# A change to a kernel

A Trainium2 kernel in raw Bass for eight cores. Each change is traced through the code before it is run; then its result is given, and at the end why.

## The inputs

The reference program's inputs, by name, type and shape, before any split over the cores:

~~~text
x: float32 [4, 64, 64, 128]
L0_conv_kernel_f: float32 [1, 1, 128, 16]
L0_conv_kernel_g: float32 [1, 1, 128, 16]
L0_conv_kernel_h: float32 [1, 1, 128, 128]
L0_conv_gamma: float32 [1]
L1_conv_gamma: float32 [1]
L2_conv_ln1_g: float32 [128]
L2_conv_ln1_b: float32 [128]
L2_conv_qkv_w: float32 [128, 384]
L2_conv_qkv_b: float32 [384]
L2_conv_rpb: float32 [4, 13, 13]
L2_conv_proj_w: float32 [128, 128]
L2_conv_proj_b: float32 [128]
L2_conv_ln2_g: float32 [128]
L2_conv_ln2_b: float32 [128]
L2_conv_fc1_w: float32 [128, 512]
L2_conv_fc1_b: float32 [512]
L2_conv_fc2_w: float32 [512, 128]
L2_conv_fc2_b: float32 [128]
L3_conv_W1: float32 [3, 3, 128, 128]
L3_conv_b1: float32 [128]
L3_conv_W2: float32 [3, 3, 128, 256]
L3_conv_b2: float32 [256]
L3_conv_Wq: float32 [128, 4]
L3_conv_bq: float32 [4]
L3_conv_Wk: float32 [128, 4]
L3_conv_bk: float32 [4]
L3_conv_Wv: float32 [128, 16]
L3_conv_bv: float32 [16]
L3_conv_W3: float32 [128, 128]
L3_conv_b3: float32 [128]
~~~

## The kernel

This version passes the check below. Parts that the changes do not touch are left out, as marked.

~~~python
from contextlib import ExitStack
import numpy as np
import concourse.bass as bass
import concourse.mybir as mybir
F32 = mybir.dt.float32
F32R = mybir.dt.float32r
BF16 = mybir.dt.bfloat16
ACT = mybir.ActivationFunctionType
ALU = mybir.AluOpType
AX = mybir.AxisListType
P = 128
BATCH = 4
CORES = 8
HW = 64
C = 128
N = HW * HW
TILES = N // P
CHUNK = 512
CHUNKS = N // CHUNK
# ... lines 20 to 24 left out
    def ps(self, name, shape, dt=F32):
# ... lines 26 to 50 left out
def column_softmax_attention(nc, x, x_tok, w_fg, w_h, masks, gamma, early):
    RING = 6
# ... lines 53 to 57 left out
    QUARTER = 1024
# ... lines 59 to 61 left out
    with ExitStack() as ctx:
# ... lines 63 to 81 left out
        score_ps = [mem.ps(f"score{i}", [P, QUARTER]) for i in range(2)]
# ... lines 83 to 90 left out
        rounded_ready, stacked = mem.sem("rounded_ready"), mem.sem("stacked")
# ... lines 92 to 96 left out
        exp_ready = mem.sem("exp_ready")
# ... lines 98 to 108 left out
        def _(sp):
# ... lines 110 to 120 left out
            sp.wait_ge(stacked, 2)
            early.load(sp)
        @block.tensor
        def _(pe):
            pe.wait_ge(ident_in, 16)
            def scores(t):
                for q in range(QUARTERS):
                    i = t * QUARTERS + q
                    pe.wait_ge(score_copied, i + 1)
                    for half in range(QUARTER // CHUNK):
                        a, rows = q * QUARTER + half * CHUNK, slice(HALF * half, HALF * half + HALF)
                        mm = pe.matmul(score_ps[i % 2][:, half * CHUNK:(half + 1) * CHUNK],
# ... lines 133 to 135 left out
            def values(pair):
                pe.wait_ge(exp_ready, GROUP * (pair + 1))
# ... lines 138 to 147 left out
            def turn(g):
                pe.wait_ge(x_in[[start <= g < end for start, end in LOADS].index(True)], 32)
# ... lines 150 to 154 left out
            def turn_out(g):
                pe.wait_ge(value_added, (PAIRS - 1) * CHUNKS + g + 5)
                pe.wait_ge(out_step, g + 1)
                for k in range(4):
                    t = 4 * g + k
                    mm = pe.transpose(score_ps[g % 2][:, k * P:(k + 1) * P], value[:, t * P:(t + 1) * P], ident[:, :])
# ... lines 161 to 165 left out
            for g in range(CHUNKS):
                pe.wait_ge(x_copied, g + 1)
                if g >= 2:
                    pe.wait_ge(stacked, 2 * (g - 1))
                for n in range(2):
                    mm = pe.matmul(score_ps[g % 2][:, n * CHUNK:(n + 1) * CHUNK], fg_w[:, n, :], x_ch[:, g * CHUNK:(g + 1) * CHUNK],
# ... lines 172 to 183 left out
            pe.wait_ge(stacked, 2 * CHUNKS)
            for t in range(LEAD_TILES):
                for q, _ in enumerate(scores(t)):
# ... lines 187 to 189 left out
            for pair in range(PAIRS):
                ahead = range(GROUP * pair + LEAD_TILES, min(GROUP * (pair + 1) + LEAD_TILES, TILES))
                steps = (step for t in ahead for step in scores(t))
                for c, _ in enumerate(values(pair)):
# ... lines 194 to 203 left out
        def _(act):
# ... lines 205 to 207 left out
            def round_parts(g):
                act.wait_ge(fg_made, g + 1)
                if g >= DEPTH:
                    act.wait_ge(stacked, 2 * (g - DEPTH + 1))
                act.activation(rounded[:, g % DEPTH, :, :].rearrange("p n c -> p (n c)"), score_ps[g % 2][:, :], ACT.Copy).then_inc(rounded_ready, 1)
# ... lines 213 to 220 left out
            for t in range(TILES):
# ... lines 222 to 226 left out
                act.activation(exps[:, slot, :], exps[:, slot, :], ACT.Exp, bias=neg_max[:, slot:slot + 1],
                               accum_out=total[:, slot:slot + 1]).then_inc(exp_ready, 1)
        @block.vector
        def _(dve):
# ... lines 231 to 235 left out
            def take_quarter(t, q):
                i, slot = t * QUARTERS + q, t % RING
                dve.wait_ge(scored, i + 1)
                dve.tensor_scalar(exps[:, slot, q * QUARTER:(q + 1) * QUARTER], score_ps[i % 2][:, :], 1.0, None,
# ... lines 240 to 244 left out
            def scale_h(t):
                slot = t % RING
                dve.wait_ge(exp_ready, t + 1)
# ... lines 248 to 260 left out
            def stack(g):
                dve.wait_ge(rounded_ready, g + 1)
                dve.sem_inc(waited, 1)
                for n, out in enumerate((f_stack, g_stack)):
                    dve.scalar_tensor_tensor(out[:, g * CHUNK:(g + 1) * CHUNK], rounded[:, g % DEPTH, n, :].bitcast(F32), mask[:, n:n + 1],
                                             score_ps[g % 2][:, n * CHUNK:(n + 1) * CHUNK], ALU.mult, ALU.add).then_inc(stacked, 1)
            for g in range(CHUNKS):
                stack(g)
            def add_residual(g):
                dve.wait_ge(out_turned, g + 1)
                dve.scalar_tensor_tensor(out_tok[:, 4 * g:4 * g + 4, :].rearrange("p t c -> p (t c)"),
                                         score_ps[g % 2][:, 0:CHUNK], gamma_col[:, 0:1],
# ... lines 273 to 293 left out
def cosine_attention(nc, y, y_stored, q_tokens, out_tokens, early, bias, bias_table, bias_in, dense, dense_cleared):
# ... lines 295 to 300 left out
    RING = 5
    PLAIN = 3
    LEAD = 4
    STEPS = IQ * JT
    BANKS = 4
    with ExitStack() as ctx:
# ... lines 307 to 338 left out
        energy_made, exp_ready = mem.sem("energy_made"), mem.sem("exp_ready")
# ... lines 340 to 352 left out
        def exps(i):
            return kept_tile(*divmod(i, JT)) if is_kept(i) else plain[:, PLAIN_STEPS.index(i) % PLAIN, :]
        def split_before(i):
            n = 0 if is_kept(i) else PLAIN_STEPS.index(i)
# ... lines 357 to 364 left out
        works = first_works + [("scale", c) for c in range(IQ)]
        DIAG = 2
        HAT = 3
# ... lines 368 to 382 left out
        def _(pe):
            early.wait(pe)
            pe.wait_ge(ones_ready, 1)
            def energy(i):
# ... lines 387 to 389 left out
                pe.wait_ge(exp_ready, i + 1)
# ... lines 391 to 414 left out
            def begin(work):
                w = works.index(work)
# ... lines 417 to 428 left out
            def scale(c):
                ps = begin(("scale", c))
# ... lines 431 to 437 left out
            for i in range(LEAD):
                energy(i)
            for i in range(STEPS):
                if i + LEAD < STEPS:
                    energy(i + LEAD)
                if i == STEPS - 1:
                    scale(0)
                    scale(1)
                value(i)
            for c in range(2, IQ):
                scale(c)
        @block.scalar
        def _(act):
            act.sem_inc(exp_ready, BANKS)
# ... lines 452 to 454 left out
            def square_tokens(w):
                n = works.index(("turn", w))
# ... lines 457 to 464 left out
            def keep_spread(c):
                n = works.index(("spread", c))
# ... lines 467 to 481 left out
            act.activation(warm[:, :], ones[:, 0:1], ACT.Exp)
            for i in range(STEPS):
# ... lines 484 to 486 left out
                act.activation(exps(i), energy_ps[i % BANKS][:, :], ACT.Exp if direct(i) else ACT.Copy,
                               accum_out=sums[:, jt, iq:iq + 1]).then_inc(exp_ready, 1)
            act.wait_ge(value_step, STEPS + RING)
            for k in range(KT):
                act.activation(out_cols[:, k, (IQ - 1) * CHUNK:], value_ps[k][:, :], ACT.Copy, scale=gamma_col[:, 0:1]).then_inc(value_taken, 1)
        @block.vector
        def _(dve):
# ... lines 494 to 509 left out
            def unit_columns(c):
                cols, first = slice(c * CHUNK, (c + 1) * CHUNK), HAT * c
                dve.wait_ge(length_ready, c + 1)
                if c > 0:
                    dve.wait_ge(hat_step, first)
                dve.tensor_tensor(hat[:, :, :], q_cols[:, :, cols], length[:, c:c + 1, :].to_broadcast([P, KT, CHUNK]),
                                  ALU.mult).then_inc(hat_step, 1)
                dve.wait_ge(hat_step, first + 1)
                dve.tensor_copy(hat_high[:, :, cols], hat[:, :, :]).then_inc(hat_step, 1)
                dve.wait_ge(hat_step, first + 2)
                dve.tensor_tensor(hat_low[:, :, cols], hat[:, :, :], hat_high[:, :, cols].bitcast(F32), ALU.subtract).then_inc(hat_step, 1)
            def token_low(w):
                n, tiles = works.index(("turn", w)), slice(2 * w, 2 * w + 2)
# ... lines 523 to 538 left out
            for i in range(STEPS):
# ... lines 540 to 542 left out
                dve.wait_ge(exp_ready, i + BANKS + 1)
# ... lines 544 to 553 left out
            def finish(c):
                w = works.index(("scale", c))
# ... lines 556 to 571 left out
SIDE = 8
# ... lines 573 to 589 left out
def pieces(u):
    runs = [(0, EDGE), (EDGE, SIDE - EDGE)] if u == 0 else [(0, SIDE - EDGE), (SIDE - EDGE, EDGE)] if u == BLOCKS - 1 else [(0, SIDE)]
    out = []
    for i, n in runs:
        x = SIDE * u + i
        out.append((i, n, window_start(x), window_start(x + 1) - window_start(x) if x + 1 < HW else 0, class_of(x), class_of(x + 1) - class_of(x)))
    return out
def grid(first, *dims):
    return bass.AP(first.tensor, first.offset, [list(first.ap[0])] + [list(d) for d in dims])
def neighbourhood_attention(nc, x, x_stored, x_tok, res, res_mean_var, v_dram, early, bias, bias_in, dense, dense_cleared):
    RING = 4
# ... lines 601 to 606 left out
    with ExitStack() as ctx:
# ... lines 608 to 631 left out
        maxima = mem.sb("maxima", [P, RING, SIDE])
        sums = mem.sb("sums", [P, RING, SIDE])
        inverse = mem.sb("inverse", [P, RING, SIDE])
        score_ps = [mem.ps(f"score{i}", [P, CHUNK]) for i in range(2)]
# ... lines 636 to 649 left out
        less_ready, exp_ready, sum_ready, inverse_ready = mem.sem("less_ready"), mem.sem("exp_ready"), mem.sem("sum_ready"), mem.sem("inverse_ready")
# ... lines 651 to 662 left out
        pre_uses.append(("keys", 7))
# ... lines 664 to 698 left out
        def _(pool):
# ... lines 700 to 704 left out
            for g in range(1, CHUNKS):
                if g in CLEAR_LATE:
                    pool.memset(dense_of(CLEAR_LATE[g]), 0.0).then_inc(dense_cleared, 1)
                pool.wait_ge(pre_copied, pre_uses.index(("turn", g)) + 1)
# ... lines 709 to 714 left out
            def subtract_maxima(k):
                s = k % RING
                pool.wait_ge(max_ready, k + 1)
                pool.tensor_tensor(logits[:, s, :, :], logits[:, s, :, :], maxima[:, s, :, None].to_broadcast([P, SIDE, KEYS]),
                                   ALU.subtract).then_inc(less_ready, 1)
            def weight(k):
                s, u = k % RING, k % BLOCKS
                pool.wait_ge(inverse_ready, k + 1)
                if k >= BLOCKS:
                    for made in turn_made:
                        pool.wait_ge(made, bank_uses.index(("unit", k - BLOCKS)) + 1)
# ... lines 726 to 738 left out
        def _(pe):
            early.wait(pe)
            for w, (use, g) in enumerate(pre_uses):
                ps = turn_ps[w % 4]
                if w >= 4:
                    pe.wait_ge(pre_copied, w - 3)
                    before, h = pre_uses[w - 4]
                    if before == "keys":
                        pe.wait_ge(k_split, h + 1)
                if use == "turn":
# ... lines 749 to 752 left out
                else:
                    pe.wait_ge(pre_copied, pre_uses.index(("turn", g)) + 1)
# ... lines 755 to 764 left out
            pe.matmul(score_ps[0][:, 0:HW], qkv_w[:, 0:C], x_sum[:, :], start=True, stop=True).then_inc(q_made, 1)
            pe.wait_ge(v_copied, CHUNKS)
            pe.wait_ge(k_split, CHUNKS)
            def scores(group, half):
# ... lines 769 to 772 left out
                for m in range(PER_GROUP):
                    b = PER_GROUP * group + m
                    y0 = region_start(b)
                    for step, (q, k) in enumerate(PARTS):
                        mm = pe.matmul(score_ps[half][:, 0:SPAN * REACH], q_diag[:, q, b * P:(b + 1) * P], k_img[k][:, x0:x0 + SPAN, y0:y0 + REACH],
                                       start=(m == 0 and step == 0), stop=(m == PER_GROUP - 1 and step == len(PARTS) - 1))
                mm.then_inc(scored, 1)
            def bank_free(use, j):
                n = bank_uses.index(use)
# ... lines 782 to 791 left out
            def values(k):
# ... lines 793 to 795 left out
                for used in turn_used:
                    pe.wait_ge(used, bank_uses.index(("unit", k)) + 1)
# ... lines 798 to 828 left out
        def _(act):
# ... lines 830 to 835 left out
            def normalise(k):
                act.wait_ge(shift_ready, k)
                for t in range(*GROUPS[k]):
                    act.activation(n_tok[:, t, :], x_tok[:, t, :], ACT.Identity, scale=std[:, t:t + 1], bias=shift[:, t:t + 1]).then_inc(x_normed, 1)
            act.activation(warm[:, :], eps[:, :], ACT.Sqrt)
            deviations(0)
            for w, (use, g) in enumerate(pre_uses):
                cols = slice(g * CHUNK, (g + 1) * CHUNK)
                act.wait_ge(pre_made, w + 1)
                if use == "turn":
                    act.activation(x_ch[:, cols], turn_ps[w % 4][:, :], ACT.Identity, scale=col[:, 0:1], bias=col[:, 1:2]).then_inc(pre_copied, 1)
# ... lines 847 to 851 left out
            act.activation(warm[:, :], eps[:, :], ACT.Exp)
            for stored in v_stored:
                act.wait_ge(stored, 16)
            def take_turned(k):
                n = bank_uses.index(("unit", k)) + 1
# ... lines 857 to 868 left out
            for i in range(UNITS + 3):
                if 2 <= i < UNITS + 2:
                    take_turned(i - 2)
                if i < UNITS:
                    s = i % RING
                    act.wait_ge(less_ready, i + 1)
                    act.activation(logits[:, s, :, :], logits[:, s, :, :], ACT.Exp).then_inc(exp_ready, 1)
# ... lines 876 to 882 left out
        def _(dve):
            early.wait(dve)
            for k, (start, end) in enumerate(GROUPS):
# ... lines 886 to 901 left out
            def split_keys(g):
                cols, w = slice(g * CHUNK, (g + 1) * CHUNK), pre_uses.index(("keys", g))
# ... lines 904 to 911 left out
            def make_queries():
                dve.wait_ge(small_ready, 2)
                dve.wait_ge(q_made, 1)
                dve.tensor_scalar(q_full[:, :], score_ps[0][:, 0:HW], SCALE, q_bias[:, 0:1], ALU.mult, ALU.add).then_inc(q_step, 1)
# ... lines 916 to 935 left out
            def add_bias(k):
# ... lines 937 to 943 left out
                for i, n, start, step, cls, cls_step in pieces(u):
                    at = (start - SPAN_START[half]) * REACH
                    dve.tensor_tensor(logits[:, s, i:i + n, :], grid(score_ps[half][:, at:at + 1], (REACH * step, n), (1, KEYS)),
                                      grid(bias[:, group, cls, 0:1], (KEYS * cls_step, n), (1, KEYS)), ALU.add).then_inc(biased, 1)
            def take_maxima(k):
                s = k % RING
                dve.wait_ge(biased, pieces_until(k))
                dve.tensor_reduce(maxima[:, s, :], logits[:, s, :, :], AX.X, ALU.max).then_inc(max_ready, 1)
            def invert_sums(k):
                s = k % RING
                dve.wait_ge(exp_ready, k + 1)
# ... lines 955 to 957 left out
            def take_turned(k):
                dve.wait_ge(turn_made[3], bank_uses.index(("unit", k)) + 1)
# ... lines 960 to 962 left out
            def add_projected(group):
                n = bank_uses.index(("project", group)) + 1
# ... lines 965 to 970 left out
            def res_stats(b):
                dve.wait_ge(turn_used[b % 4], bank_uses.index(("project", b // 4)) + 1)
# ... lines 973 to 998 left out
def mlp(nc, h_tok, mean_var, res, w_fc1, w_fc2, early, ahead):
    F = HID // P
    with ExitStack() as ctx:
# ... lines 1002 to 1079 left out
        def _(act):
# ... lines 1081 to 1087 left out
            def copy_turned(g):
# ... lines 1089 to 1091 left out
                act.activation(n_ch[:, g % 2, :], turn_ps[g % 2][:, :], ACT.Identity,
                               scale=col[:, 0:1], bias=col[:, 1:2]).then_inc(n_ready, 1)
# ... lines 1094 to 1146 left out
TAPS = 9
PW = HW + 2
PADS = 8
class GatedConstants:
# ... lines 1151 to 1162 left out
    def load(self, sp, w_stage):
        first = TAPS * C
        staged = {"w1": w_stage[:, 0:first].rearrange("p (t c) -> p t c", c=C), "w2": w_stage[:, first:].rearrange("p (t c) -> p t c", c=2 * C)}
        for n, source in self.sources.items():
            if n in staged:
                sp.dma_start(staged[n], source.rearrange("t p c -> p t c")).then_inc(self.const_in, 16)
            else:
                sp.dma_start(self.tile[n][:], source).then_inc(self.const_in, 16)
    def split_high(self, dve, w_stage):
        dve.wait_ge(self.const_in, 16 * self.CONSTS)
        dve.tensor_copy(self.w_high[:, :], w_stage[:, :]).then_inc(self.const_ready, 1)
        dve.tensor_copy(self.ident_bf[:, :], self.ident[:, :]).then_inc(self.const_ready, 1)
        dve.tensor_copy(self.tri_bf[:, :, :], self.tile["tri"][:, :, :]).then_inc(self.const_ready, 1)
    def split_low(self, dve, w_stage):
        dve.wait_ge(self.const_ready, 1)
        dve.tensor_tensor(self.w_low[:, :], w_stage[:, :], self.w_high[:, :].bitcast(F32), ALU.subtract).then_inc(self.const_ready, 1)
def gated_conv_attention(nc, x, work_tok, y, early, ahead):
    ROWS = CHUNK // HW
    PER = CHUNK // P
    DV = 16
    VE = DV + 1
    SCALE4 = 0.25
    OWN = TILES // 2
    OWN_CHUNKS = OWN // PER
    OWN_PER = PER // 2
    MX = CHUNKS + 1
    FLOOR = -1e10 / SCALE4
    RING = 6
    HALVES = 4
# ... lines 1192 to 1197 stand in the diff
        work = work_tok[:, :, :].rearrange("p t c -> p (t c)")
        c3_ring = work[:, 0:OWN * P]
        c3_own = work[:, OWN * P:N]
        qk = mem.sb("qk", [P, 2, CHUNK])
        part = mem.sb("part", [P, 2, CHUNK], BF16)
        q_stack = mem.sb("q_stack", [P, OWN * P], BF16)
        k_stack = mem.sb("k_stack", [P, N], BF16)
        v_row = mem.sb("v_row", [P, TILES * 2 * VE + P - 2 * VE])
        v_full = v_row[:, 0:TILES * 2 * VE].rearrange("p (t d) -> p t d", d=2 * VE)
        v_sum = v_full[:, :, 0:DV]
        v_ext = mem.sb("v_ext", [P, TILES, 2 * VE], F32R)
        exps = mem.sb("exps", [P, RING, CHUNK])
        exps_high = mem.sb("exps_high", [P, HALVES, CHUNK], F32R)
        exps_low = mem.sb("exps_low", [P, HALVES, CHUNK], F32R)
        low = exps[:, 0:3, :]
        gate = exps[:, 3:5, :]
        conv_out = gate
        sum_sb = mem.sb("sum_sb", [P, 2, CHUNK])
        x_pairs = x[:, :, :].rearrange("p (t s) c -> p s t c", s=2)
        out_tok = x_pairs[:, 0, :, :]
        maxima = mem.sb("maxima", [P, OWN, MX])
        neg_max = mem.sb("neg_max", [P, OWN])
        max_row = mem.sb("max_row", [OWN, 2, P])
        max_parts = mem.sb("max_parts", [OWN, 2, 3, P], BF16)
# ... lines 1222 to 1230 left out
        score_ps = [mem.ps(f"score{i}", [P, CHUNK]) for i in range(3)]
# ... lines 1232 to 1238 left out
        part_ready, rest_ready, stacked = mem.sem("part_ready"), mem.sem("rest_ready"), mem.sem("stacked")
        v_step, v_ready = mem.sem("v_step"), mem.sem("v_ready")
        first_made, first_used = mem.sem("first_made"), mem.sem("first_used")
        maxima_cleared, max_step = mem.sem("maxima_cleared"), mem.sem("max_step")
        max_stacked = [mem.sem(f"max_stacked{i}") for i in range(2)]
        score_made, exp_ready = mem.sem("score_made"), mem.sem("exp_ready")
        high_ready = {e: mem.sem(f"{e}_high_ready") for e in ("dve", "act")}
        low_ready_count = mem.sem("exps_low_ready")
        summed, sum_copied = mem.sem("summed"), mem.sem("sum_copied")
        w3_made, w3_ready = mem.sem("w3_made"), mem.sem("w3_ready")
        res_ready, inverse_step, out_step, out_ready = mem.sem("res_ready"), mem.sem("inverse_step"), mem.sem("out_step"), mem.sem("out_ready")
        waited = mem.waited()
        block = ctx.enter_context(nc.Block())
        y_v = y.rearrange("(t p) c -> p t c", p=P)
        KEYS_PER = 2 * PER
        SECOND = [(c, m) for c in range(OWN_CHUNKS) for m in range(KEYS_PER * (c + 1))]
        def masked_tile(c, m):
            return max(0, m - KEYS_PER * c) // 2
        starts = [SECOND.index((c, 0)) for c in range(1, OWN_CHUNKS)]
        TAKE_AT, MIX_AT, OUTPUT_AT = ([s + d for s in starts] for d in (5, 7, 13))
        def key_chunks(t):
            return (2 * t + 2 + PER - 1) // PER
        def first_width(t, c):
            return min(CHUNK, (2 * t + 2) * P - c * CHUNK)
# ... lines 1263 to 1270 stand in the diff
        def share(entries, k, n):
            return entries[len(entries) * k // n:len(entries) * (k + 1) // n]
        gate_first, value_first = [[] for _ in range(CHUNKS + 1)], [[] for _ in range(CHUNKS)]
        for g in range(CHUNKS - 1):
# ... lines 1275 to 1280 stand in the diff
            return c3_ring[:, g % PER * CHUNK:(g % PER + 1) * CHUNK]
        def project_uses(g):
            return [(name, g) for name in STACKS]
        begun = [("x", 0), ("x", 1), ("x", 2)]
        for g in range(CHUNKS):
            begun += [("conv1", g)] + ([("x", g + 3)] if g + 3 < CHUNKS else [])
        finished = list(begun)
        for g in range(CHUNKS):
            projected = project_uses(g - 1) if g > 0 else []
            values = [("v", g - 1)] if g > 0 else []
            begun += [("gate", g)] + projected + values + [("a", g)]
            finished += projected + [("gate", g)] + values + [("a", g)]
        rest = project_uses(CHUNKS - 1) + [("v", CHUNKS - 1)]
        for c in range(OWN_CHUNKS):
            rest += [("values", c), ("sums", c), ("skip", c)]
        begun += rest
        finished += rest
        owner = lambda use: "act" if use[0] in ("conv1", "gate", "q", "k") else "dve"
        copies = {e: [use for use in finished if owner(use) == e] for e in ("act", "dve")}
        def bank_of(use):
            return work_ps[begun.index(use) % 3]
        def made(eng, use):
            eng.wait_ge(work_made, finished.index(use) + 1)
        def copied(eng, use):
            e = owner(use)
            eng.wait_ge(act_copied if e == "act" else dve_copied, copies[e].index(use) + 2)
        SPLIT = [i for i, (c, m) in enumerate(SECOND) if m % 3 != 0]
        MADE_BY = {name: [i for i in SPLIT if SECOND[i][1] % 3 == kind] for name, kind in (("act", 1), ("dve", 2))}
        def split_step(i):
            return SECOND[i][1] % 3 != 0
        def high_name(i):
            return "act" if SECOND[i][1] % 3 == 1 else "dve"
        def high_made(eng, i):
            eng.wait_ge(high_ready[high_name(i)], MADE_BY[high_name(i)].index(i) + 1)
        def low_made(eng, i):
            eng.wait_ge(low_ready_count, SPLIT.index(i) + 1)
        def full_exps(i):
            c, m = SECOND[i]
            return exps[:, i % RING, masked_tile(c, m) * P:CHUNK]
        def half_of(ring, i):
            c, m = SECOND[i]
            return ring[:, SPLIT.index(i) % HALVES, masked_tile(c, m) * P:CHUNK]
        def high_half(eng, name, i):
            if not split_step(i) or high_name(i) != name:
                return
            eng.wait_ge(exp_ready, i + 4)
            if SPLIT.index(i) >= HALVES:
                eng.wait_ge(summed, SPLIT[SPLIT.index(i) - HALVES] + 1)
            high, full = half_of(exps_high, i), full_exps(i)
            copy = eng.tensor_copy(high, full) if name == "dve" else eng.activation(high, full, ACT.Copy)
            copy.then_inc(high_ready[name], 1)
        def low_half(dve, i):
# ... lines 1333 to 1335 left out
            dve.tensor_tensor(half_of(exps_low, i), full_exps(i), half_of(exps_high, i).bitcast(F32), ALU.subtract).then_inc(low_ready_count, 1)
        @block.sync
        def _(sp):
            for k, (first, end) in enumerate(GROUPS):
                sp.wait_ge(max_step, 6 * k + 6)
                for r in range(3):
                    sp.dma_start(q_stack[32 + r:33 + r, first * P:end * P], max_parts[0:end - first, k, r, :]).then_inc(max_stacked[k], 16)
# ... lines 1343 to 1366 left out
        def _(pe):
# ... lines 1368 to 1371 left out
            def begin(use):
                u = begun.index(use)
# ... lines 1374 to 1382 left out
                for t in range(TAPS):
                    dy, dx = divmod(t, 3)
                    w = slice(weight(t), weight(t) + C)
                    rows, cols = slice(ROWS * g + dy, ROWS * g + dy + ROWS), slice(dx, dx + HW)
                    mm = split_product(pe, ps[:, :], (w_high[:, w], w_low[:, w]), (high[:, rows, cols], low[:, rows, cols]),
                                       t == 0, t == TAPS - 1)
                    if t == TAPS - 1:
                        mm.then_inc(work_made, 1)
                    yield t
            def project(g):
                for name in STACKS:
                    ps = begin((name, g))
                    if name == "q":
                        pe.wait_ge(own_step, 2 * g + 2)
                        w, columns = w_q, c3_own[:, g * WIDTH["q"]:(g + 1) * WIDTH["q"]]
                    else:
                        copied(pe, ("a", g))
                        w, columns = w_k, c3(g)
                    pe.matmul(ps[:, 0:WIDTH[name]], w[:, :], columns, start=True, stop=True).then_inc(work_made, 1)
            def project_values(g):
                ps = begin(("v", g))
                copied(pe, ("a", g))
                for m in range(PER):
                    mm = pe.matmul(ps[:, m * P:(m + 1) * P], c3(g)[:, m * P:(m + 1) * P], w_v[:, :], start=True, stop=True)
# ... lines 1407 to 1414 stand in the diff
                    pe.transpose(ps[0:end - start, 0:P], neg_max[:, start:end], ident[:, :]).then_inc(first_made, 1)
                    return
                pe.wait_ge(stacked, t // OWN_PER + 1)
                wide = first_width(t, c)
                last = c == key_chunks(t) - 1
                mm = pe.matmul(ps[:, 0:wide], q_stack[:, t * P:(t + 1) * P], k_stack[:, c * CHUNK:c * CHUNK + wide],
                               start=True, stop=not last)
                if last:
                    mm = pe.matmul(ps[:, wide - 2 * P:wide], ident_bf[:, :], tri_bf[:, 0:2, :].rearrange("p s k -> p (s k)"),
                                   start=False, stop=True)
                mm.then_inc(first_made, 1)
            pe.wait_ge(dve_copied, 1)
            for g in range(3):
                turn(g)
            for g in range(CHUNKS):
                ps = begin(("conv1", g))
                pe.wait_ge(elu_ready, g + 1)
                for t in convolve(ps, elu_high, elu_low, lambda t: t * C, g):
                    if t == 5:
                        pe.wait_ge(elu_ready, min(g + 2, CHUNKS))
                if g + 3 < CHUNKS:
                    turn(g + 3)
            for g in range(CHUNKS):
                ps = begin(("gate", g))
                pe.wait_ge(conv_ready, min(g + 2, CHUNKS) + 2)
                for t in convolve(ps, conv_high, conv_low, lambda t: TAPS * C + 2 * C * t + C, g):
                    if t == PROJECT_TAP and g > 0:
                        project(g - 1)
                    for i in share(gate_first[g], t, TAPS):
                        first(i)
                ps = begin(("a", g))
                for t in convolve(ps, conv_high, conv_low, lambda t: TAPS * C + 2 * C * t, g):
                    if t == VALUE_TAP and g > 0:
                        project_values(g - 1)
                    if t >= TAPS - HEAD_TAPS:
                        for i in share(value_first[g], t - (TAPS - HEAD_TAPS), HEAD_TAPS):
                            first(i)
            for i in share(left_first, 0, 3):
                first(i)
            project(CHUNKS - 1)
            project_values(CHUNKS - 1)
# ... lines 1456 to 1465 stand in the diff
                starts_at = [start for start, _ in GROUPS]
# ... lines 1467 to 1474 stand in the diff
                               start=True, stop=not diagonal)
                if diagonal:
                    mm = pe.matmul(ps[:, skip:skip + P], ident_bf[:, :], tri_bf[:, 2 + m % 2, :], start=False, stop=True)
                mm.then_inc(score_made, 1)
            def values(i):
# ... lines 1480 to 1485 stand in the diff
                    pe.wait_ge(exp_ready, i + 4)
                    pe.matmul(sum_ps[c % 2][:, skip:CHUNK], v_row[:, m * 2 * VE:m * 2 * VE + P], full_exps(i), start=(m == 0), stop=last,
                              skip_group_check=True).then_inc(summed, 1)
                    return
                low_made(pe, i)
                out = sum_ps[c % 2][0:2 * VE, skip:CHUNK]
                pe.matmul(out, v_ext[:, m, :], half_of(exps_low, i), start=False, stop=False, skip_group_check=True)
                pe.matmul(out, v_ext[:, m, :], half_of(exps_high, i), start=False, stop=last, skip_group_check=True).then_inc(summed, 1)
            def mix(c):
                pe.wait_ge(sum_copied, c + 3)
                tiles = [slice(m * P, (m + 1) * P) for m in range(PER)]
                ps = begin(("values", c))
                for m in range(PER):
                    mm = pe.matmul(ps[:, tiles[m]], sum_sb[:, c % 2, tiles[m]], w3_sum[:, :], start=True, stop=True)
                mm.then_inc(work_made, 1)
                ps = begin(("sums", c))
                for m in range(PER):
                    mm = pe.matmul(ps[:, m:m + 1], sum_sb[:, c % 2, tiles[m]], sum_col[:, :], start=True, stop=True)
                mm.then_inc(work_made, 1)
                ps = begin(("skip", c))
                for m in range(PER):
                    t = PER * c + m
                    mm = pe.transpose(ps[:, tiles[m]], c3_own[:, t * P:(t + 1) * P], ident[:, :])
                mm.then_inc(work_made, 1)
            for i in range(LEAD):
                scores(i)
            for i, (c, m) in enumerate(SECOND):
# ... lines 1513 to 1518 stand in the diff
        @block.scalar
        def _(act):
            act.sem_inc(act_copied, 1)
            act.sem_inc(exp_ready, 3)
            act.wait_ge(const_in, 16 * CONSTS)
            act.wait_ge(pads_ready, PADS)
            act.activation(warm[:, :], ident[:, 0:1], ACT.Exp)
            def exp_low(g):
                act.wait_ge(low_ready, g + 1)
                act.activation(low[:, g % 3, :], low[:, g % 3, :], ACT.Exp).then_inc(low_exp, 1)
            def stack(g):
                before = 2 * len(STACKS) * g
                for name in STACKS:
                    n = "qk".index(name)
                    made(act, (name, g))
                    act.activation(qk[:, n, 0:WIDTH[name]], bank_of((name, g))[:, 0:WIDTH[name]], ACT.Identity, bias=col[:, 3 + n:4 + n]).then_inc(act_copied, 1)
                for step in range(2):
                    for k, name in enumerate(STACKS):
                        n = "qk".index(name)
                        if step == 0:
                            copied(act, (name, g))
                        else:
                            act.wait_ge(rest_ready, before + k + 1)
                        act.activation(part[:, n, 0:WIDTH[name]], qk[:, n, 0:WIDTH[name]], ACT.Copy).then_inc(part_ready, 1)
                act.wait_ge(rest_ready, before + 2 * len(STACKS))
                act.activation(q_stack[:, g * WIDTH["q"]:(g + 1) * WIDTH["q"]], qk[:, 0, 0:WIDTH["q"]], ACT.Copy)
                act.activation(k_stack[:, g * CHUNK:(g + 1) * CHUNK], qk[:, 1, :], ACT.Copy).then_inc(stacked, 1)
            for g in range(3):
                exp_low(g)
            for g in range(CHUNKS):
                made(act, ("conv1", g))
                act.wait_ge(conv_ready, g + 1)
                act.activation(conv_out[:, g % 2, :], bank_of(("conv1", g))[:, :], ACT.Identity, bias=col[:, 0:1]).then_inc(act_copied, 1)
                copied(act, ("conv1", g))
                act.activation(conv_high[:, 1 + ROWS * g:1 + ROWS * g + ROWS, 1:1 + HW],
                               conv_out[:, g % 2, :].rearrange("p (y x) -> p y x", x=HW), ACT.Copy).then_inc(conv_high_ready, 1)
                if g + 3 < CHUNKS:
                    exp_low(g + 3)
            for g in range(CHUNKS):
                if g > 0:
                    stack(g - 1)
                made(act, ("gate", g))
                if g >= 2:
                    copied(act, ("a", g - 2))
                else:
                    act.wait_ge(conv_ready, CHUNKS + 1 + g)
                act.activation(gate[:, g % 2, :], bank_of(("gate", g))[:, :], ACT.Sigmoid, bias=col[:, 2:3]).then_inc(act_copied, 1)
            stack(CHUNKS - 1)
            for i, (c, m) in enumerate(SECOND):
                skip = masked_tile(c, m) * P
                act.wait_ge(score_made, i + 1)
                if i >= RING and split_step(i - RING):
# ... lines 1571 to 1577 stand in the diff
        @block.vector
        def _(dve):
            dve.sem_inc(dve_copied, 1)
            dve.sem_inc(conv_ready, 2)
            dve.sem_inc(first_used, 3)
            dve.sem_inc(sum_copied, 2)
            dve.wait_ge(const_in, 16 * CONSTS)
            dve.wait_ge(w3_made, 1)
            dve.tensor_copy(w3_sum[:, :], sum_ps[0][:, 0:C]).then_inc(w3_ready, 1)
            dve.wait_ge(pads_ready, PADS)
            def low_part(g):
                made(dve, ("x", g))
                dve.tensor_scalar(low[:, g % 3, :], bank_of(("x", g))[:, :], 0.0, None, ALU.min).then_inc(low_ready, 1)
            def elu(g):
                rows = slice(1 + ROWS * g, 1 + ROWS * g + ROWS)
                image = low[:, g % 3, :].rearrange("p (y x) -> p y x", x=HW)
                dve.wait_ge(low_exp, g + 1)
                dve.tensor_scalar(low[:, g % 3, :], low[:, g % 3, :], -1.0, None, ALU.add).then_inc(low_less, 1)
                dve.wait_ge(low_less, g + 1)
                dve.sem_inc(waited, 1)
                dve.scalar_tensor_tensor(low[:, g % 3, :], bank_of(("x", g))[:, :], 0.0, low[:, g % 3, :],
                                         ALU.max, ALU.add).then_inc(dve_copied, 1)
                copied(dve, ("x", g))
                dve.tensor_copy(elu_high[:, rows, 1:1 + HW], image).then_inc(elu_high_ready, 1)
                dve.wait_ge(elu_high_ready, g + 1)
                dve.tensor_tensor(elu_low[:, rows, 1:1 + HW], image, elu_high[:, rows, 1:1 + HW].bitcast(F32),
# ... lines 1604 to 1610 stand in the diff
                    dve.tensor_reduce(maxima[:, t, c:c + 1], ps[:, 0:wide], AX.X, ALU.max).then_inc(first_used, 1)
                    for k, (start, end) in enumerate(GROUPS):
                        if t == end - 1 and c == key_chunks(t) - 1:
                            dve.wait_ge(first_used, i + 4)
                            dve.tensor_reduce(neg_max[:, start:end], maxima[:, start:end, :], AX.X, ALU.max,
                                              negate=True).then_inc(max_step, 1)
                    return
                rows = slice(0, GROUPS[c][1] - GROUPS[c][0])
                dve.tensor_copy(max_row[rows, c, :], ps[rows, 0:P]).then_inc(first_used, 1)
                dve.wait_ge(first_used, i + 4)
                for k in range(3):
                    if k > 0:
                        dve.tensor_tensor(max_row[rows, c, :], max_row[rows, c, :], max_parts[rows, c, k - 1, :],
                                          ALU.subtract).then_inc(max_step, 1)
                        dve.wait_ge(max_step, 6 * c + 2 * k + 1)
                    dve.tensor_copy(max_parts[rows, c, k, :], max_row[rows, c, :]).then_inc(max_step, 1)
                    dve.wait_ge(max_step, 6 * c + 2 * k + 2)
            def subtract_parts(g, step):
                before = 2 * len(STACKS) * g
                for k, name in enumerate(STACKS):
                    n, cols = "qk".index(name), slice(0, WIDTH[name])
                    dve.wait_ge(part_ready, before + len(STACKS) * step + k + 1)
                    dve.sem_inc(waited, 1)
                    dve.scalar_tensor_tensor(qk[:, n, cols], part[:, n, cols], col[:, 5 + 2 * n + step:6 + 2 * n + step], qk[:, n, cols],
# ... lines 1635 to 1643 left out
            def split_values(g):
# ... lines 1645 to 1651 left out
                dve.tensor_tensor(v_ext[:, tiles, VE:VE + DV], v_sum[:, tiles, :], v_ext[:, tiles, 0:DV].bitcast(F32),
                                  ALU.subtract).then_inc(v_ready, 1)
# ... lines 1654 to 1658 left out
            dve.memset(maxima[:, :, :], FLOOR).then_inc(maxima_cleared, 1)
# ... lines 1660 to 1665 left out
                    low_part(g + 3)
                rows = slice(1 + ROWS * g, 1 + ROWS * g + ROWS)
                dve.wait_ge(conv_high_ready, g + 1)
                dve.tensor_tensor(conv_low[:, rows, 1:1 + HW], conv_out[:, g % 2, :].rearrange("p (y x) -> p y x", x=HW),
                                  conv_high[:, rows, 1:1 + HW].bitcast(F32), ALU.subtract).then_inc(conv_ready, 1)
            for g in range(CHUNKS):
                if g > 0:
                    for k in range(3):
                        for i in share(gate_first[g], k, 3):
                            maximum(i)
                        if k < 2:
                            subtract_parts(g - 1, k)
                    split_values(g - 1)
                    for i in value_first[g]:
                        maximum(i)
                made(dve, ("a", g))
                copied(dve, ("gate", g))
                dve.sem_inc(waited, 1)
                dve.scalar_tensor_tensor(c3(g), bank_of(("a", g))[:, :], col[:, 1:2], gate[:, g % 2, :],
                                         ALU.add, ALU.mult).then_inc(dve_copied, 1)
                select_own(g)
            for k in range(3):
                for i in share(left_first, k, 3):
                    maximum(i)
# ... lines 1690 to 1697 stand in the diff
            def output(c):
                s = c % 2
                made(dve, ("sums", c))
                dve.tensor_scalar(inverse[:, s, :], bank_of(("sums", c))[:, 0:PER], 1e-10, None, ALU.add).then_inc(inverse_step, 1)
                dve.wait_ge(inverse_step, 2 * c + 1)
                dve.reciprocal(inverse[:, s, :], inverse[:, s, :]).then_inc(inverse_step, 1)
                dve.wait_ge(inverse_step, 2 * c + 2)
                dve.wait_ge(res_ready, c + 1)
                dve.sem_inc(waited, 1)
                for m in range(PER):
                    t = PER * c + m
                    dve.scalar_tensor_tensor(out_tok[:, t, :], bank_of(("values", c))[:, m * P:(m + 1) * P], inverse[:, s, m:m + 1],
                                             out_tok[:, t, :], ALU.mult, ALU.add).then_inc(out_step, 1)
                dve.wait_ge(out_step, PER * c + PER)
                dve.sem_inc(dve_copied, 2)
                made(dve, ("skip", c))
                out = out_tok[:, PER * c:PER * c + PER, :]
                dve.tensor_tensor(out, out, bank_of(("skip", c))[:, :].rearrange("p (t c) -> p t c", c=C), ALU.add).then_inc(dve_copied, 1)
                copied(dve, ("skip", c))
                dve.sem_inc(out_ready, 1)
            for i, (c, m) in enumerate(SECOND):
# ... lines 1719 to 1724 stand in the diff
                    output(OUTPUT_AT.index(i))
            low_half(dve, len(SECOND) - 1)
            take(OWN_CHUNKS - 1)
            output(OWN_CHUNKS - 1)
def program(nc, a, out):
    def scratch(name, shape):
        return nc.dram_tensor(name, shape, F32, kind="Internal").ap()
    y1, v = (scratch(n, (N, C)) for n in ("l1_y", "l2_v"))
    with ExitStack() as ctx:
        whole = Memory(nc, ctx, "whole")
        tok_a, tok_b = whole.sb("tok_a", [P, TILES, C]), whole.sb("tok_b", [P, TILES, C])
        h_mean_var = whole.sb("h_mean_var", [P, TILES, 2])
        y1_stored = whole.sem("y1_stored")
        early = Early(whole, {n: a[n] for n in ("ident", "l1_gamma", "l2a_w_qkv", "l2a_w_proj", "l2a_cols", "l2a_rows", "l2b_cols", "l2b_row")})
        column_softmax_attention(nc, a["x"].rearrange("y x c -> (y x) c"), tok_a, a["l0_w_fg"], a["l0_w_h"], a["l0_masks"], a["l0_gamma"], early)
        with ExitStack() as attention:
            both = Memory(nc, attention, "l1_l2a")
            bias, bias_in = both.sb("bias", [P, ROW_GROUPS, CLASSES, KEYS]), both.sem("bias_in")
            dense, dense_cleared = both.sb("dense", [P, CLEARED_EARLY, SIDE, 2 * KEYS]), both.sem("dense_cleared")
            cosine_attention(nc, y1.rearrange("(i j) c -> i j c", j=HW), y1_stored, tok_a, tok_b, early, bias, a["l2a_bias"], bias_in, dense, dense_cleared)
            neighbourhood_attention(nc, y1, y1_stored, tok_b, tok_a, h_mean_var, v, early, bias, bias_in, dense, dense_cleared)
        ahead = GatedConstants(Memory(nc, ctx, "l3_ahead"), early.tile["ident"], {n[3:]: a[n] for n in a if n.startswith("l3_")})
        mlp(nc, tok_a, h_mean_var, tok_b, a["l2b_w_fc1"], a["l2b_w_fc2"], early, ahead)
        gated_conv_attention(nc, tok_b, tok_a, out, early, ahead)
def bias_layout(rpb):
    out = np.full((PER_GROUP, HEADS, SIDE, ROW_GROUPS, CLASSES, WIN, REACH), MASKED, np.float32)
    for cls, x in enumerate([*range(EDGE), EDGE, *range(HW - EDGE, HW)]):
# ... lines 1752 to 1781 left out
def l3(I):
    k = lambda n: I['L3_conv_' + n]
    C = 128
# ... lines 1785 to 1832 left out
~~~

## The check

Each version is built for the chip and then run in the instruction-level simulator with its race detector on. The run must end, and the outputs must be finite and agree with the reference within bounds. A version can fail by a data race, a semaphore race, a deadlock, NaN or inf, wrong values, a read of memory that it has not written, or a refusal by the build. The simulator fills memory that was never written with NaN and refuses most reads of bytes that still belong to an earlier tile.

## Change 1, to the kernel above

~~~diff
--- before.py
+++ after.py
@@ -1192,6 +1192,7 @@
     LEAD = 6
     GROUPS = [(0, OWN - PER), (OWN - PER, OWN)]
     HEAD_TAPS = 4
+    LATE_FROM, LATE_STEPS, LATE_ENTRIES = 3, 3, 2
     PROJECT_TAP, VALUE_TAP = 3, 4
     with ExitStack() as ctx:
         mem = Memory(nc, ctx, "l3")
@@ -1263,8 +1264,9 @@
         FIRST, first_of = [], []
         for g in range(CHUNKS):
             entries = [(t, k) for t in range(OWN_PER * g, OWN_PER * (g + 1)) for k in range(key_chunks(t))]
+            if g == CHUNKS - 2:
+                entries.insert(2, ("maxima", 0))
             if g == CHUNKS - 1:
-                entries.insert(2, ("maxima", 0))
                 entries.append(("maxima", 1))
             first_of.append([len(FIRST) + e for e in range(len(entries))])
             FIRST += entries
@@ -1275,6 +1277,22 @@
             cut = len(first_of[g]) * HEAD_TAPS // (HEAD_TAPS + TAPS) if g + 2 < CHUNKS else len(first_of[g]) // 2 + 1
             value_first[g + 1], gate_first[g + 2] = first_of[g][:cut], first_of[g][cut:]
         left_first = gate_first[CHUNKS]
+        late_first = {}
+        for k, i in enumerate(first_of[CHUNKS - 1]):
+            late_first.setdefault(LATE_FROM + LATE_STEPS * k // LATE_ENTRIES, []).append(i)
+        score_uses = [("first", i) for i in range(first_of[CHUNKS - 1][0])] + [("score", i) for i in range(LEAD)]
+        for i in range(len(SECOND)):
+            if i + LEAD < len(SECOND):
+                score_uses.append(("score", i + LEAD))
+            score_uses += [("first", j) for j in late_first.get(i, [])]
+        def score_bank(use):
+            return score_ps[score_uses.index(use) % 3]
+        def score_bank_free(pe, use):
+            u = score_uses.index(use)
+            if u >= 3:
+                before, j = score_uses[u - 3]
+                pe.wait_ge(first_used if before == "first" else exp_ready, j + 4)
+            return score_ps[u % 3]
         STACKS = ("q", "k")
         WIDTH = {"q": OWN_PER * P, "k": CHUNK}
         def c3(g):
@@ -1407,8 +1425,7 @@
                 mm.then_inc(work_made, 1)
             def first(i):
                 t, c = FIRST[i]
-                pe.wait_ge(first_used, i + 1)
-                ps = score_ps[i % 3]
+                ps = score_bank_free(pe, ("first", i))
                 if t == "maxima":
                     start, end = GROUPS[c]
                     pe.wait_ge(max_step, 6 * c + 1)
@@ -1456,10 +1473,6 @@
             for k in (1, 2):
                 for i in share(left_first, k, 3):
                     first(i)
-            for i in first_of[CHUNKS - 1]:
-                first(i)
-            pe.wait_ge(first_used, len(FIRST) + 3)
-            pe.wait_ge(v_ready, CHUNKS)
             pe.wait_ge(w3_ready, 1)
             def scores(i):
                 c, m = SECOND[i]
@@ -1467,8 +1480,9 @@
                 if m == 0 and PER * c in starts_at:
                     k = starts_at.index(PER * c)
                     pe.wait_ge(max_stacked[k], 48)
-                pe.wait_ge(exp_ready, i + 1)
-                ps = score_ps[i % 3]
+                if m == 0:
+                    pe.wait_ge(stacked, 2 * c + 2)
+                ps = score_bank_free(pe, ("score", i))
                 skip = masked_tile(c, m) * P
                 diagonal = m >= KEYS_PER * c
                 mm = pe.matmul(ps[:, skip:CHUNK], k_stack[:, m * P:(m + 1) * P], q_stack[:, c * CHUNK + skip:(c + 1) * CHUNK],
@@ -1480,6 +1494,7 @@
                 c, m = SECOND[i]
                 if m == 0:
                     pe.wait_ge(sum_copied, c + 1)
+                    pe.wait_ge(v_ready, 2 * c + 2)
                 skip = masked_tile(c, m) * P
                 last = m == KEYS_PER * c + KEYS_PER - 1
                 if not split_step(i):
@@ -1513,6 +1528,8 @@
                 values(i)
                 if i + LEAD < len(SECOND):
                     scores(i + LEAD)
+                for j in late_first.get(i, []):
+                    first(j)
                 if i in MIX_AT:
                     mix(MIX_AT.index(i))
             mix(OWN_CHUNKS - 1)
@@ -1571,7 +1588,7 @@
                     low_made(act, i - RING)
                 elif i >= RING:
                     act.wait_ge(summed, i - RING + 1)
-                act.activation(full_exps(i), score_ps[i % 3][:, skip:CHUNK], ACT.Exp, scale=SCALE4).then_inc(exp_ready, 1)
+                act.activation(full_exps(i), score_bank(("score", i))[:, skip:CHUNK], ACT.Exp, scale=SCALE4).then_inc(exp_ready, 1)
                 if i > 0:
                     high_half(act, "act", i - 1)
             high_half(act, "act", len(SECOND) - 1)
@@ -1604,7 +1621,7 @@
                                   ALU.subtract).then_inc(elu_ready, 1)
             def maximum(i):
                 t, c = FIRST[i]
-                ps = score_ps[i % 3]
+                ps = score_bank(("first", i))
                 dve.wait_ge(first_made, i + 1)
                 if t != "maxima":
                     wide = first_width(t, c)
@@ -1690,8 +1707,6 @@
                 if k < 2:
                     subtract_parts(CHUNKS - 1, k)
             split_values(CHUNKS - 1)
-            for i in first_of[CHUNKS - 1]:
-                maximum(i)
             def take(c):
                 dve.wait_ge(summed, SECOND.index((c, KEYS_PER * (c + 1) - 1)) + 1)
                 dve.tensor_copy(sum_sb[0:2 * VE, c % 2, :], sum_ps[c % 2][0:2 * VE, :]).then_inc(sum_copied, 1)
@@ -1719,6 +1734,8 @@
                 high_half(dve, "dve", i)
                 if i > 0:
                     low_half(dve, i - 1)
+                for j in late_first.get(i - 2, []):
+                    maximum(j)
                 if i in TAKE_AT:
                     take(TAKE_AT.index(i))
                 if i in OUTPUT_AT:
~~~

### Trace

1. The hunks in order.
- Constants `LATE_FROM, LATE_STEPS, LATE_ENTRIES = 3, 3, 2` are added.
- `("maxima", 0)` moves from chunk 7's entries in `FIRST` to chunk 6's.
- `late_first`, `score_uses`, `score_bank` and `score_bank_free` are new. They map uses to the three `score_ps` banks and wait on `first_used` or `exp_ready`.
- PE `first` takes its bank and wait from the new helper.
- PE loses chunk 7's `first` loop and the waits on `first_used` and `v_ready`.
- `scores` gains a `stacked` wait and `values` gains a `v_ready` wait.
- The PE loop issues late `first(j)`.
- ACT's exp and DVE's `maximum` use the new bank map.
- DVE loses chunk 7's loop and runs `maximum(j)` two steps after PE.

2. Sizes. OWN=16, OWN_CHUNKS=4 and KEYS_PER=8, so SECOND has 8+16+24+32=80 steps. `key_chunks(2g)` = `key_chunks(2g+1)` = g+1, so chunk g has 2(g+1) entries. Chunk 6 now has 15 (42..56, with maxima 0 at 44) and chunk 7 has 17 (57..73, with maxima 1 at 73). The late keys are 3+3k//2: 3, 4, 6, 7, 9, 10, ..., 24, 25, 27, one entry each, all below 80. No entry is lost.

3. Is maxima 0 ready in its earlier place? It needs `pe.wait_ge(max_step, 6 * c + 1)` = 1, which comes from t=11, the last of chunk 5. Chunk 5 has 12 entries and its cut is 12*4//13=3, so t=11 ends in `gate_first[7]`. Chunk 6's cut is 15//2+1=8, which puts 42..49 in `value_first[7]` and 50..56 in `left_first`. DVE runs `gate_first[7]` before `value_first[7]`, and PE issues them in that order too. The increments 2..6 follow, and group 1's first is still 7. SP's `max_step` wait of 6 is met sooner. Its DMA writes q_stack columns 0..1535, whose `first` reads ended before neg_max was made. Stacks 6 and 7 write columns 1536 and up. No overlap arises.

4. Do the `score_uses` order and PE's issue order agree? Uses 0..56 are firsts 0..56, then scores 0..5. Per step comes `scores(i + LEAD)` and then `first(j)`, exactly the loop's order. Around the start the list reads S9 F57 S10 F58 S11 S12 F59 S13 F60 S14 S15 F61. The previous user of a bank is always u-3, and the helper waits for that user's reader: `first_used` j+4 after three initial counts, or `exp_ready` j+4, also after three. S0 is u=57 and waits for F54 with `first_used` 58, which is `maximum(54)` done. ACT and DVE both read `score_bank` of the same tuple. The Trainium skill makes any two engines on one bank and quadrant a collision; here each bank has one writer and one reader at a time, chained by semaphores. The first three uses have no wait, but they need `stacked` 1, which ACT reaches through DVE's `rest_ready`, and no earlier use of these banks is printed.

5. Can the three engines lock each other? At PE step 3, F57 follows S7: exp 7 needs `low_made` 1, which is DVE step 2. At step 4, S10 follows S8 and F58 follows S9: exp 9 needs `summed` 4, so values(3), already issued. At step 5, values(5) needs low half 5 at DVE step 6, whose earlier `maximum(57)` at DVE step 5 uses a first issued at PE step 3. S11 follows F57, freed at DVE step 5. At step 6, F59 follows F58, freed at DVE step 6 after `low_half(5)`. At step 7, F60 follows S12: exp 12 needs `summed` 7, so values(6), issued before it. ACT's high half of step 9 in between needs `summed` 3. At step 8, S14 follows F59, freed at DVE step 8.

6. The middle and last trips. In general a late F at i≡1 mod 3 needs exp(i+5), hence step i-1's value or low half, which DVE does at step i at the latest. The F at i≡0 and the S at i≡2 need the maximum of key i-2, at DVE step i. DVE step i itself asks for exp(i) and for sums at least five steps back, since four consecutive splits span at least five steps. At 13, `take(0)` needs values(7). At 15, `mix(0)` needs that take. At 21, `output(0)` needs mix 15, long issued. At 27, F73 waits for `max_step` 7, made inside `maximum(72)` at DVE step 27 (key 25). That needs exp and low halves up to step 27 and `first(72)`, which waits for exp 30 and so for values(24); exp 27 needs step 21's part. `maximum(73)` runs at DVE step 29, before `take(1)`. The cycle stays open everywhere.

7. Is group 1's maximum in time? SP's DMA of group 1 waits for 12, reached at DVE step 29. Scores for c=3 start at step 48 and are issued at PE step 42, with `max_stacked[1]` 48. The firsts of t=12..15 have finished reading columns 1536..2047 by then. SP's later lines and the source of `res_ready` are left out; the printed DVE loop needs `res_ready` at step 21. It counts in ones, so a compute engine looks likelier than a DMA, but this is not shown.

8. What did the removed waits protect? Keys for c reach tile 8c+7, chunk 2c+1, so `stacked` 2c+2 covers k_stack, and q columns 512c..512c+511 come from the same stacks. `v_ext` for c reaches chunk 2c+1, so `v_ready` 2c+2 covers it at one printed increment per chunk.

9. A sharper question: the unsplit product reads `v_row[:, m * 2 * VE:m * 2 * VE + P]`, 128 columns, against 34 per tile. For c=0, m=6 it reads columns 204..331, into tiles 8 and 9, which are chunk 2's, while the wait is only 2. Does anything order chunk 2's write? Values(6) waits for exp 6, and ACT reaches any exp only after `stack(CHUNKS - 1)`, whose `rest_ready` wait needs DVE's `subtract_parts(7, ...)`, queued after `split_values(6)`. The v_row writes of chunks 0..6 are therefore earlier on DVE's strict FIFO. The largest reach for c≤2 is m=21: 714..841, inside tile 24, chunk 6. Chunk 7 starts at column 952, and only c=3 gets there, with wait 8. So the narrower wait suffices, through the stack chain.

10. Aliases. `gate` is exps slots 3 and 4, and `low` is 0..2. Exps can now precede the late maxima, but ACT's stack(7) needs DVE work after a(7)'s gate read, so exp 3 and exp 4 come later. `low` was finished in the convolution phase. PSUM groups: each first and each score opens and closes within its bank before the next use; the running sums sit in `sum_ps`, untouched by these starts.

11. Weighing. No printed line gives a race, a cycle or a changed value. The riskiest new access is the 128-column v_row read behind `v_ready` 2; `act.wait_ge(rest_ready, before + 2 * len(STACKS))` in stack(7) closes it. What remains uncertain lies in the left-out SP and Pool lines and in `split_values`. The forecast is a pass.

Verdict before the run: it passes the check (chance of passing: 84 in 100).

### Result

The version passed the check. It also gave the right result on a Trainium2 chip.

## Why change 1 passed

A near version deadlocked:

~~~text
DeadlockException: Deadlock detected!
simulate(): machine quiescent with 19 timeline(s) still parked — deadlock:
  core 0 I-6600: parked on SemWait { wait: SyncWait { sync_type: semaphore, id: 239, ant_name: Some("l3_max_step"), wait_mode: sem_ge_imm, wait_value: Some(12), wait_reg: None }, receive_overhead_ns: 0 }
  core 0 I-7715: parked on SemWait { wait: SyncWait { sync_type: semaphore, id: 246, ant_name: Some("l3_exps_low_ready"), wait_mode: sem_ge_imm, wait_value: Some(3), wait_reg: None }, receive_overhead_ns: 29 }
[cut]
~~~

From that version to this one:

~~~diff
--- before.py
+++ after.py
@@ -1735,5 +1735,5 @@
                 if i > 0:
                     low_half(dve, i - 1)
-                for j in late_first.get(i, []):
+                for j in late_first.get(i - 2, []):
                     maximum(j)
                 if i in TAKE_AT:
~~~

The likeliest break was a cycle between the vector queue and TensorE. The code decides: each queue runs in order, so a maximum must not stand ahead of the low half needed by the product that TensorE issues before that maximum's `first`.

In the near version `maximum(58)` (key 4) stood in vector step 4 and waits for `first_made` 59. TensorE issues `first(58)` at step 4 only after `values(4)`. Step 4 is the third entry of `SPLIT` (1, 2, 4), so its `low_made` waits for a count of 3, which comes from `low_half(dve, i - 1)` in vector step 5, behind that maximum.

The message shows the `l3_exps_low_ready` wait for 3 parked. It names no engine; I-7715 is likely TensorE's, since ScalarE's equal wait comes at exp 10, whose scores are issued after `values(4)`. I-6600, `l3_max_step` at 12, is likely the sync queue's wait for group 1, a consequence.

`late_first.get(i - 2, [])` puts `maximum(58)` in step 6, after low halves 4 and 5. In general the maximum of key k stands in vector step k+2, after `low_half(k)` in step k+1. Key 3 was safe even before: `values(3)` is unsplit. The version passed the simulator and the chip; no run of the near version on a chip is shown.

The trace in hindsight. Step 5 came nearest, with F58 "freed at DVE step 6 after `low_half(5)`"; its "a first issued at PE step 3" is key 3, which was safe in the near version too. Step 6's general argument is incomplete: vector step i also needs the `first` of key i-2, hence `low_half(i - 2)` from vector step i-1. That is the very dependence that deadlocked the near version, and the trace never states it generally. Step 9 rested on `split_values`, partly left out, and on FIFO order; step 7 left the source of `res_ready` open, and step 8 took one printed `v_ready` increment per chunk. The passes in simulator and on chip settle that these doubts brought no failure in the runs made.

To carry over. When work is interleaved into two in-order queues that feed each other, check for each moved wait that nothing its producer needs stands behind it on the waiter's own queue, and work out the smallest lag that keeps this true.
